# A change to a kernel

A Trainium2 kernel in raw Bass. Each change is traced through the code before it is run; then its result is given, and at the end why.

## The inputs

From the reference program:

~~~python
kernel_name = 'mk_perceiver_d1_seqx_r8_464c55'
~~~

The reference program's inputs, by name, type and shape:

~~~text
x: float32 [2, 32, 512]
ctx_4096: float32 [2, 512, 512]
L0_xattn_W_lin1: float32 [64, 256]
L0_xattn_b_lin1: float32 [64]
L0_xattn_W_lin2: float32 [64, 256]
L0_xattn_b_lin2: float32 [64]
L0_xattn_W_conv1: float32 [32, 64]
L0_xattn_W_conv2: float32 [64, 64]
L0_xattn_W_conv3: float32 [32, 128]
L0_attn_up_w: float32 [128, 512]
L0_attn_gate_w: float32 [128, 512]
L0_attn_local_point: float32 [128]
L0_attn_local_approx_output: float32 [512, 128]
L0_attn_fuse_weight: float32 [512, 128, 6]
L0_attn_discount_factor: float32 [6]
L0_attn_ffn_gate_w: float32 [1248, 512]
L0_attn_ffn_up_w: float32 [1248, 512]
L0_attn_ffn_down_w: float32 [512, 1248]
L0_ffn_weight: float32 [512, 512]
L0_ffn_lora_A: float32 [8, 512, 16]
L0_ffn_lora_B: float32 [8, 16, 512]
L0_ffn_gw1: float32 [32, 512]
L0_ffn_gb1: float32 [32]
L0_ffn_ln_gamma: float32 [32]
L0_ffn_ln_beta: float32 [32]
L0_ffn_gw2: float32 [8, 32]
L0_ffn_gb2: float32 [8]
~~~

## The kernel

This version passes the check below. Parts that the changes do not touch are left out, as marked.

~~~python
import concourse.bass as bass
from concourse import mybir
from contextlib import ExitStack
F32 = mybir.dt.float32
F16 = mybir.dt.float16
BF16 = mybir.dt.bfloat16
I32 = mybir.dt.int32
ALU = mybir.AluOpType
ACT = mybir.ActivationFunctionType
AX = mybir.AxisListType.X
P = 128
B, C, N = 2, 32, 512
K = 10
LEFT = K // 2
M = 4
BITS = 10
NK = N // P
PB = 3
SLOT = 32
BLOCKS = 43
PIECES = 4
PTS = BLOCKS * PB
PTS_LAST = N - (PIECES - 1) * PTS
COLS = BLOCKS * SLOT
NC = BLOCKS * K
STEPS = 2 * B * PIECES
PERMS = ([2, 0, 3, 1], [1, 3, 0, 2])
THIRDS = [(0, 16), (16, 16), (32, 11)]
FSW = LEFT + PIECES * PTS + K
OUT_CH = [C, 2 * C]
QBUF = 5
LINE = list(range(B * PIECES)) + [None] * 2 + list(range(B * PIECES, 2 * B * PIECES))
RANKS_LATER = [[0, 2, 4, 6, 8, 10], [1, 3, 5], [7, 12, 9, 14], [11, 13, 15]]
LATER_ORDER = sum(RANKS_LATER, [])
TAIL_AT = [LINE.index(PIECES * i + PIECES - 1) + 4 for i in range(2 * B)]
HALF_AT = [LINE.index(PIECES * i + 1) + 4 for i in range(B, 2 * B)]
CONV3_AT = LINE.index(2 * B * PIECES - 1) + 1
ROWS_AT = CONV3_AT + 2
FEATURES_AT = [1] + [t + 1 for t in TAIL_AT[:B]]
LAST_STEP = TAIL_AT[-1]
WINDOWS_AT = [[g for g in range(2, STEPS)
               if max(LINE.index(g) - (2 if g % PIECES else 1), 0 if g < PIECES else FEATURES_AT[g // PIECES - 1]) == t]
              for t in range(LAST_STEP + 1)]
def piece_at(t):
    return LINE[t] if 0 <= t < len(LINE) else None
def pieces_up_to(t):
    return sum(g is not None for g in LINE[:max(t + 1, 0)])
def fresh(t):
    ahead = piece_at(t + 1)
    return t in FEATURES_AT and ahead is not None and ahead == PIECES * (1 + FEATURES_AT.index(t))
def value_chunks(g):
    first = B * PIECES
    return 3 * min(g, first) + 6 * max(0, g - first)
F = 1248
FCH = [(i * P, min(P, F - i * P)) for i in range((F + P - 1) // P)]
NF = len(FCH)
FBANKS = [(0, 512, 0), (512, 512, 4), (1024, F - 1024, 8)]
S = 128
G = 6
E = 8
R = 16
T = B * C
CAP = int(3.0 * T / E)
EPS = 1e-5
SCALE = float(1.0 / 32 ** 0.5)
CONST_WIDTHS = [("own", PB), ("i10", K), ("negblk", P), ("posblk", P), ("eps", 1), ("nhalf", 1), ("point", 32),
                ("digit_w", 16), ("rep", P), ("mean0", P), ("mean1", P), ("ones", P), ("off", PB)]
CONST_AT = {name: (sum(w for _, w in CONST_WIDTHS[:i]), w) for i, (name, w) in enumerate(CONST_WIDTHS)}
CONST_W = sum(w for _, w in CONST_WIDTHS)
def gate_up(banks, j):
    n = FBANKS[j][1]
    if j == 2:
        return banks[6][0:T, 0:n], banks[6][0:T, n:2 * n]
    return banks[2 + 2 * j][0:T, 0:n], banks[3 + 2 * j][0:T, 0:n]
def perceiver_layer(nc, x, coords, consts, ident, wlin, wconv, blin, wc3, upgate, local, fuse, gate, up, ffn2a, ffn2b,
                    moe1, moe2, moe3, rowc, gw2, out):
    ctx = ExitStack()
    with ctx:
        def sb(name, shape, dt=F32):
            return ctx.enter_context(nc.sbuf_tensor(name, shape, dt))
        def sem(name):
            return ctx.enter_context(nc.semaphore(name))
        def view(t, p0, np_, off, dims):
            base = t[p0:p0 + np_, :]
            return bass.AP(base.tensor, base.offset + off, [list(base.ap[0])] + [list(d) for d in dims])
        cst = sb("cst", [P, CONST_W])
        def const(name):
            a, w = CONST_AT[name]
            return cst[:, a:a + w]
# ... lines 90 to 176 left out
        s_ps = ctx.enter_context(nc.psum_tensor("s_ps", [P, 3 * 512], F32))
        v_ps = ctx.enter_context(nc.psum_tensor("v_ps", [P, 2 * 512], F32))
        mt_ps = ctx.enter_context(nc.psum_tensor("mt_ps", [P, 512], F32))
        r_ps = ctx.enter_context(nc.psum_tensor("r_ps", [P, 512], F32))
        z_ps = ctx.enter_context(nc.psum_tensor("z_ps", [P, 512], F32))
        banks = [s_ps[:, 0:512], s_ps[:, 512:1024], s_ps[:, 1024:1536], v_ps[:, 0:512], v_ps[:, 512:1024],
                 mt_ps[:, :], r_ps[:, :], z_ps[:, :]]
        def later_bank_at(i):
            n = LATER_ORDER.index(i)
            return (0, 1, 2, 3, 4, 5)[n] if n < 6 else (3, 4, 5)[n % 3]
        def later_bank(i):
            return banks[later_bank_at(i)]
# ... lines 189 to 223 left out
        sorted_ready = sem("sorted_ready")
        fs_ready = sem("fs_ready")
        fold_ready = sem("fold_ready")
        fold_used = sem("fold_used")
# ... lines 228 to 234 left out
        mt_ready = sem("mt_ready")
        sub_ready = sem("sub_ready")
        exp_ready = sem("exp_ready")
        sum_ready = sem("sum_ready")
# ... lines 239 to 244 left out
        h_ready = sem("h_ready")
        hs_ready = sem("hs_ready")
        hs_used = sem("hs_used")
        gc_used = sem("gc_used")
# ... lines 249 to 285 left out
        def wait_features(eng, g):
            eng.wait_ge(fs_ready, 2 * (g // PIECES + 1))
            if g >= QBUF:
                eng.wait_ge(bd_act_ready, 2 * (g - QBUF + 1))
                eng.wait_ge(bd_dve_ready, 2 * (g - QBUF + 1))
                eng.wait_ge(v_ready, value_chunks(g - QBUF + 1))
        def windows_of(eng, g):
            lb, q = divmod(g, PIECES)
            b, first = lb % B, q * PTS
            near = view(fs, 0, P, b * FSW + first, [[PB, BLOCKS], [1, PB], [1, K]])
            mid = view(f4, 0, P, b * PIECES * PTS + first, [[PB, BLOCKS], [1, PB], [0, K]])
            dst = view(qc, 0, P, (g % QBUF) * COLS, [[SLOT, BLOCKS], [K, PB], [1, K]])
            return eng.tensor_tensor(dst, near, mid, ALU.subtract)
        def wait_windows(eng, g):
            lb, q = divmod(g, PIECES)
            if q:
                eng.wait_ge(q_ready, (PIECES - 1) * lb + q)
            else:
                eng.wait_ge(q_first_ready, lb + 1)
# ... lines 305 to 333 left out
        def _(pool):
            step = [0]
            def link(ins):
                step[0] += 1
                ins.then_inc(pool_step, 1)
                pool.wait_ge(pool_step, step[0])
# ... lines 340 to 352 left out
            def rstd(n, col, np_):
                pool.wait_ge(var_ready, n + 1)
                t, w = col
                link(pool.tensor_tensor(t, t, eps_of(np_, w), ALU.add))
                pool.tensor_tensor(t, t, half_of(np_, w), ALU.pow).then_inc(rstd_ready, 1)
            def eps_of(np_, w):
                return view(cst, 0, np_, CONST_AT["eps"][0], [[0, w]])
            def half_of(np_, w):
                return view(cst, 0, np_, CONST_AT["nhalf"][0], [[0, w]])
            def windows(g):
                wait_features(pool, g)
                windows_of(pool, g).then_inc(q_ready, 1)
            def spread_max(g):
                pool.wait_ge(max_ready, g + 1)
                if g >= 1:
                    pool.wait_ge(mt_ready, g)
                pool.tensor_tensor(view(md, 0, P, 0, [[K, BLOCKS], [1, K]]),
                                   view(mx, 0, P, 0, [[1, BLOCKS], [0, K]]),
                                   view(cst, 0, P, CONST_AT["i10"][0], [[0, BLOCKS], [1, K]]),
                                   ALU.mult).then_inc(md_ready, 1)
            rstd(0, (mv[0:C, 1:4:2], 2), C)
            pool.wait_ge(keys_ready, 1)
            for i in range(2 * M):
                at = CONST_AT["digit_w"][0] + (i % 2) * B * M + M + i // 2
                pool.tensor_scalar(lw[1][:, i * N:(i + 1) * N], src2, cst[:, at:at + 1], None, ALU.mult)\
                    .then_inc(late_weights_ready, 1)
            windows(1)
            for t in range(LAST_STEP + 1):
                if piece_at(t - 1) is not None:
                    spread_max(piece_at(t - 1))
                if t == ROWS_AT:
                    for i in range(2):
                        rstd(4 + i, (mv[0:C, 13:14], 1), C)
                if t in TAIL_AT:
                    rstd(6 if t == LAST_STEP else 1 + TAIL_AT.index(t), (mv[:, 3:4], 1), P)
                for g in WINDOWS_AT[t]:
                    if g % PIECES:
                        windows(g)
            for i in range(2):
                rstd(7 + i, (mv[0:C, 15:16], 1), C)
            rstd(9, (rst[:, 1:2], 1), T)
            rstd(10, (rst[:, 3:4], 1), T)
        @block.scalar
        def _(act):
            nc.scalar.preload_act_table_set("natural_log_exp_and_others")
            step = [0]
            def link(ins):
                step[0] += 1
                ins.then_inc(act_step, 1)
                act.wait_ge(act_step, step[0])
            counted = [0]
            def count_smaller(i, bank):
                n = counted[0]
                act.wait_ge(diff_a_ready, n + 1)
                if n >= 2:
                    act.wait_ge(counted_a, n - 1)
                act.activation(junk_sign[n % 2], bank, ACT.Sign, accum_out=sg[:, i:i + 1]).then_inc(counted_a, 1)
                counted[0] += 1
            def repeated_features(lb):
                b = lb % B
                act.wait_ge(rep_ready, lb + 1)
                if lb >= 2:
                    act.wait_ge(q_ready, (PIECES - 1) * (lb - 1))
                    act.wait_ge(q_first_ready, lb - 1)
                    act.wait_ge(centre_ready, lb - 1)
                at = b * PIECES * PTS
                act.activation(f4[:, at:at + N], r_ps[:, :], ACT.Copy).then_inc(rep_used, 1)
                link(act.activation(f16h[:], r_ps[:, :], ACT.Copy))
                act.activation(f16f[:, 0:N], f16h[:], ACT.Copy).then_inc(rep_used, 1)
            def sorted_features(lb):
                b = lb % B
                act.wait_ge(gathered, lb + 1)
                if lb == 0:
                    act.wait_ge(counted_a, 8 + len(RANKS_LATER[0]))
                act.activation(view(gs, 0, P, 0, [[P, NK], [1, M], [M, C]]),
                               view(z_ps, 0, P, 0, [[P, NK], [C, M], [1, C]]), ACT.Copy).then_inc(turned_ready, 1)
                act.wait_ge(sorted_ready, lb + 1)
                at = b * FSW
                act.activation(fs[:, at + LEFT:at + LEFT + N], z_ps[:, :], ACT.Copy).then_inc(fs_ready, 1)
                act.activation(fs[:, at + LEFT + N:at + FSW], view(z_ps, 0, P, N - 1, [[0, FSW - LEFT - N]]),
                               ACT.Copy).then_inc(fs_ready, 1)
            def centre_part(lb):
                b = lb % B
                act.wait_ge(centre_ready, lb + 1)
                if lb >= 2:
                    act.wait_ge(gc_used, lb - 1)
                w = 2 * PTS if lb >= B else PTS
                act.activation(gc[:, b * 2 * PTS:b * 2 * PTS + w], z_ps[:, 0:w], ACT.Copy).then_inc(gc_ready, 1)
            def front(g, h):
                wait_windows(act, g)
                if g >= 2:
                    act.wait_ge(s_ready, g - 1)
                act.activation(view(qbd, 32 * h, 32, (g % 2) * BLOCKS * P + 32 * h, [[P, BLOCKS], [1, SLOT]]),
                               view(qc, 32 * h, 32, (g % QBUF) * COLS, [[SLOT, BLOCKS], [1, SLOT]]),
                               ACT.Copy).then_inc(bd_act_ready, 1)
            def first_of_three(g):
                act.wait_ge(s_ready, g + 1)
                if g >= 2:
                    act.wait_ge(logit_ready, g - 1)
                o = CONST_AT["own"][0]
                act.activation(view(sc, 0, P, (g % 2) * NC, [[K, BLOCKS], [1, K]]),
                               view(s_ps, 0, P, 0, [[SLOT, BLOCKS], [1, K]]), ACT.Copy,
                               scale=cst[:, o:o + 1]).then_inc(part0_ready, 1)
            def exps(g):
                act.wait_ge(sub_ready, g + 1)
                if g >= 1:
                    act.wait_ge(sum_ready, g)
                act.activation(ex[:], sc[:, (g % 2) * NC:(g % 2) * NC + NC], ACT.Exp, scale=SCALE)\
                   .then_inc(exp_ready, 1)
            def logs(g):
                act.wait_ge(sum_ready, g + 1)
                if g >= 1:
                    act.wait_ge(logit_ready, g)
                act.activation(lr[:], r_ps[:, 0:NC], ACT.Ln).then_inc(log_ready, 1)
            def probabilities(g):
# ... lines 468 to 471 left out
                for j in range(PB):
                    act.activation(view(px, 0, P, (g % 2) * COLS + j * K, [[SLOT, BLOCKS], [1, K]]),
                                   view(pn, 0, P, 0, [[K, BLOCKS], [1, K]]), ACT.Exp,
                                   bias=cst[:, o + j:o + j + 1]).then_inc(spread_ready, 1)
            def evacuate(g, j):
                lb, q = divmod(g, PIECES)
                oc = OUT_CH[lb // B]
                side = P // oc
                t0, n = THIRDS[j]
                half = q // side if lb >= B else lb
                if lb >= B and q % side == 0 and j == 0:
                    act.wait_ge(hs_used, 2 * (lb - B) + 1 + half)
                p0 = oc * (q % side)
                act.wait_ge(h_ready, 3 * g + j + 1)
                o = half * PTS * K + t0 * PB * K
                act.activation(hs[p0:p0 + oc, o:o + n * PB * K], z_ps[p0:p0 + oc, 0:n * PB * K], ACT.Copy)\
                   .then_inc(hs_ready, 1)
            def rows_turned(b):
                act.wait_ge(xn_turned, b + 1)
                act.activation(xnT[:, :, b * C:b * C + C], view(banks[2], 0, P, b * C, [[T, NK], [1, C]]), ACT.Copy)\
                   .then_inc(xnT_ready, 1)
            for i in range(8):
                count_smaller(i, banks[2 * i % 8])
            act.wait_ge(pads_set, 11)
            repeated_features(0)
            for i in RANKS_LATER[0]:
                count_smaller(8 + i // 2, later_bank(i))
            sorted_features(0)
            centre_part(0)
            for i in RANKS_LATER[2]:
                if i % 2 == 0:
                    count_smaller(8 + i // 2, later_bank(i))
            for h in range(2):
                front(0, h)
            for t in range(LAST_STEP + 1):
                ahead, last, second, third = (piece_at(t + i) for i in (1, -1, -2, -3))
                feats = 1 + FEATURES_AT.index(t) if t in FEATURES_AT else None
                if feats and second is not None:
                    logs(second)
                if feats:
                    repeated_features(feats)
                if last is not None:
                    first_of_three(last)
                if not feats and second is not None:
                    logs(second)
                if not feats and third is not None:
                    evacuate(third, 0)
                    evacuate(third, 1)
                if second is not None:
                    probabilities(second)
                if ahead is not None and not fresh(t):
                    front(ahead, 0)
                if feats:
                    sorted_features(feats)
                if last is not None:
                    exps(last)
                if third is not None:
                    for j in range(0 if feats else 2, 3):
                        evacuate(third, j)
                if feats:
                    centre_part(feats)
                if ahead is not None and not fresh(t):
                    front(ahead, 1)
                if fresh(t):
                    for h in range(2):
                        front(ahead, h)
                if t == ROWS_AT:
                    rows_turned(0)
            rows_turned(1)
            act.wait_ge(ld_ffn, 80)
            act.activation(edf[:], local_sb[:, 1:1 + G], ACT.Exp, scale=-1.0).then_inc(edf_ready, 1)
            for j, (_, n, _) in enumerate(FBANKS):
                act.wait_ge(gu_ready, j + 1)
                if j >= 1:
                    act.wait_ge(gu_used, j)
                act.activation(sig[:, 0:n], gate_up(banks, j)[0], ACT.Exp, scale=-1.0).then_inc(gu_exp, 1)
            act.wait_ge(top_exp_in, 1)
            act.activation(mo[:, 200:201], mo[:, 199:200], ACT.Exp).then_inc(top_exp, 1)
        @block.vector
        def _(dve):
            step = [0]
            def link(ins):
                step[0] += 1
                ins.then_inc(dve_step, 1)
                dve.wait_ge(dve_step, step[0])
            def mark(ins):
                step[0] += 1
                ins.then_inc(dve_step, 1)
            def settle():
                dve.wait_ge(dve_step, step[0])
            v = dve
            norm = [0]
            def wait_rstd():
                norm[0] += 1
                dve.wait_ge(rstd_ready, norm[0])
# ... lines 567 to 569 left out
            link(v.tensor_reduce(hi, co_sb[:], AX, ALU.max))
            link(v.tensor_tensor(rng, hi, lo, ALU.subtract))
            link(v.tensor_scalar(rng, rng, 1e-6, None, ALU.add))
            link(v.reciprocal(rc, rng))
            link(v.tensor_scalar(sca, rc, float(2 ** BITS - 1), None, ALU.mult))
            v.tensor_scalar(co_sb[:], co_sb[:], lo, sca, ALU.subtract, ALU.mult).then_inc(scaled_co, 1)
            def ln_stats(src):
                for b in range(B):
                    link(v.bn_stats(bst[0:C, 6 * b:6 * b + 6], src[:, b, :]))
                    v.bn_aggr(mv[0:C, 2 * b:2 * b + 2], bst[0:C, 6 * b:6 * b + 6]).then_inc(
                        var_ready if b == B - 1 else dve_step, 1)
                    if b < B - 1:
                        step[0] += 1
                        dve.wait_ge(dve_step, step[0])
# ... lines 584 to 590 left out
            link(v.tensor_tensor(vg, vf, vq, ALU.is_gt))
            link(v.tensor_tensor(vf, vf, vg, ALU.subtract))
            link(v.tensor_scalar(vf, vf, 0.0, float(2 ** BITS - 1), ALU.max, ALU.min))
            def slot(i, n=1):
                return hx[:, 16 * i:16 * (i + n)]
            def slots(first, step_, n):
                return view(hx, 0, P, 16 * first, [[16 * step_, n], [1, 16]])
            def repeated(i, n):
                return view(hx, 0, P, 16 * i, [[0, n], [1, 16]])
# ... lines 600 to 627 left out
            X = [kx[:, 32 * (2 - c) + 16:32 * (2 - c) + 32] for c in range(3)]
# ... lines 629 to 679 left out
            def ln_apply(dst, src):
                wait_rstd()
                for b in range(B):
                    yield v.tensor_scalar(dst[:, b, :], src[:, b, :], mv[0:C, 2 * b:2 * b + 1],
                                          mv[0:C, 2 * b + 1:2 * b + 2], ALU.subtract, ALU.mult)
            for ins in ln_apply(ft[0], x_sb):
                ins.then_inc(ft_ready, 1)
            counted = [0]
            def count_below(i, bank):
                n = counted[0]
                dve.wait_ge(diff_d_ready, n + 1)
                if n >= 2:
                    dve.wait_ge(counted_d, n - 1)
                v.tensor_scalar(junk[n % 2], bank, 0.0, 0.0, ALU.is_lt, ALU.add,
                                accum_out=rk[:, i:i + 1]).then_inc(counted_d, 1)
                counted[0] += 1
# ... lines 696 to 708 left out
            def split(parts, rest, src):
                link(v.tensor_copy(parts[0], src))
                link(v.tensor_tensor(rest[0], src, parts[0], ALU.subtract))
                link(v.tensor_copy(parts[1], rest[0]))
                link(v.tensor_tensor(rest[1], rest[0], parts[1], ALU.subtract))
                return v.tensor_copy(parts[2], rest[1])
            def split_features(lb):
                dve.wait_ge(ft_turned, lb + 1)
                if lb >= 1:
                    dve.wait_ge(gathered, lb)
                split([fpartb[:, i * P:(i + 1) * P] for i in range(3)], [frest[:, i * P:(i + 1) * P] for i in range(2)],
                      z_ps[:, 0:P]).then_inc(parts_ready, 1)
            def split_weights():
                link(split([wparts[:, i * 96:(i + 1) * 96] for i in range(3)],
                           [frest[:, i * P:i * P + 96] for i in range(2)], wnb[:]))
                for half in range(3):
                    for h in range(4):
                        v.tensor_copy(view(wv, 32 * h, 32, half * 3 * P + 32 * h, [[P, 3], [1, 32]]),
                                      view(wparts, 32 * h, 32, 32 * half, [[96, 3], [1, 32]])).then_inc(wv_ready, 1)
            def turn_values(g, third):
                if g >= 2:
                    dve.wait_ge(h_ready, 3 * (g - 1))
                halves = 1 + g // (B * PIECES)
                oc = OUT_CH[g // (B * PIECES)]
                t0, n = THIRDS[third]
                for half in range(halves):
                    c = value_chunks(g) + halves * third + half
                    dve.wait_ge(v_ready, c + 1)
                    at = (g % 2) * 2 * COLS + t0 * oc + half * SLOT
                    v.transpose(view(vt, 0, P, at, [[oc, n], [1, SLOT]]), v_ps[:, (c % 2) * 512:(c % 2) * 512 + n * SLOT])\
                     .then_inc(vt_ready, 1)
            def compact(g):
                dve.wait_ge(part0_ready, g + 1)
                if g >= 1:
                    dve.wait_ge(md_ready, g)
                m0 = CONST_AT["own"][0]
                flat = view(sc, 0, P, (g % 2) * NC, [[K, BLOCKS], [1, K]])
                for j in (1, 2):
                    link(v.scalar_tensor_tensor(flat, view(s_ps, 0, P, j * K, [[SLOT, BLOCKS], [1, K]]),
                                                cst[:, m0 + j:m0 + j + 1], flat, ALU.mult, ALU.add))
                v.tensor_reduce(mx[:], flat, AX, ALU.max).then_inc(max_ready, 1)
            def subtract(g):
                dve.wait_ge(mt_ready, g + 1)
                own = sc[:, (g % 2) * NC:(g % 2) * NC + NC]
                v.tensor_tensor(own, own, mt_ps[:, 0:NC], ALU.add).then_inc(sub_ready, 1)
            def first_windows(g):
                b = g // PIECES % B
                wait_features(dve, g)
                link(windows_of(v, g))
                for i in range(LEFT):
                    w = LEFT - i
                    at = (g % QBUF) * COLS + (i // PB) * SLOT + (i % PB) * K
                    ins = v.tensor_tensor(view(qc, 0, P, at, [[1, w]]),
                                          view(fs, 0, P, b * FSW + LEFT + i + LEFT, [[0, w]]),
                                          view(f4, 0, P, b * PIECES * PTS + i, [[0, w]]), ALU.subtract)
                    if i < LEFT - 1:
                        mark(ins)
                settle()
                ins.then_inc(q_first_ready, 1)
            def front(g, h):
                wait_windows(dve, g)
                if g >= 2:
                    dve.wait_ge(s_ready, g - 1)
                v.tensor_copy(view(qbd, 32 * h, 32, (g % 2) * BLOCKS * P + 32 * h, [[P, BLOCKS], [1, SLOT]]),
                              view(qc, 32 * h, 32, (g % QBUF) * COLS, [[SLOT, BLOCKS], [1, SLOT]]))\
                 .then_inc(bd_dve_ready, 1)
            def logits(g):
                dve.wait_ge(log_ready, g + 1)
                if g >= 1:
                    dve.wait_ge(spread_ready, 3 * g)
                v.scalar_tensor_tensor(pn[:], sc[:, (g % 2) * NC:(g % 2) * NC + NC], SCALE, lr[:], ALU.mult,
                                       ALU.subtract).then_inc(logit_ready, 1)
            def records(layer, half, width, split_, short):
                last = half == layer
                for i in range(split_):
                    a = half * width + i * width // split_
                    z = half * width + (short if last and i == split_ - 1 else (i + 1) * width // split_)
                    yield P, a, z
                if last:
                    yield P - OUT_CH[layer], half * width + short, (half + 1) * width
            def tail_half(lb, half):
                l = lb // B
                if half == 0:
                    dve.wait_ge(ft_ready, 2 + lb)
                dve.wait_ge(hs_ready, 3 * PIECES * (lb + 1) - (6 if half < l else 0))
                at = (half if l else lb) * PTS * K
                pts = slice(half * PTS, half * PTS + PTS)
# ... lines 796 to 804 left out
                dve.wait_ge(hs_used, lb + 1 if l == 0 else 2 * (lb - 1) + half + 1)
            def tail(lb):
                l, b = divmod(lb, B)
                halves = 1 + l
                w = halves * PTS
                dve.wait_ge(gc_ready, lb + 1)
                centre = gc[:, b * 2 * PTS:b * 2 * PTS + w]
                tail_half(lb, l)
                link(v.tensor_scalar(hb[:, 0:w], hb[:, 0:w], 1.0 / K, None, ALU.mult))
                link(v.tensor_tensor(hu[:, 0:w], hb[:, 0:w], centre, ALU.add))
                for j, t in enumerate((hb, hu)):
                    n = 0
                    for half in range(halves):
                        for np_, a, z in records(l, half, PTS, 1, PTS_LAST):
                            mark(v.bn_stats(bsm[0:np_, 18 * j + 6 * n:18 * j + 6 * n + 6], t[0:np_, a:z]))
                            n += 1
                settle()
                mark(v.bn_aggr(mv[:, 10:12], bsm[:, 18:18 + 6 * n]))
                mark(v.bn_aggr(mv[:, 8:10], bsm[:, 0:6 * n]))
                link(v.bn_aggr(mv[:, 0:2], bst[:, 0:6 * (3 * halves + 1)]))
                v.tensor_copy(mv[:, 2:3], mv[:, 10:11]).then_inc(stat_in, 1)
                link(v.tensor_tensor(mv[:, 1:2], mv[:, 1:2], mv[:, 9:10], ALU.subtract))
                mark(v.tensor_tensor(mv[:, 1:2], mv[:, 1:2], mv[:, 11:12], ALU.add))
                link(v.tensor_tensor(hm[:, 0:w], hm[:, 0:w], centre, ALU.add))
                v.tensor_scalar(hm[:, 0:w], hm[:, 0:w], bv_sb[:, l:l + 1], None, ALU.add).then_inc(gc_used, 1)
            def tail_mean(lb):
                dve.wait_ge(stat_mean, 2 * lb + 1)
                link(v.tensor_copy(mv[:, 4:5], mt_ps[:, 440:441]))
                link(v.tensor_tensor(mv[:, 5:6], mv[:, 10:11], mv[:, 4:5], ALU.subtract))
                v.scalar_tensor_tensor(mv[:, 2:3], mv[:, 5:6], mv[:, 5:6], mv[:, 1:2], ALU.mult, ALU.add)\
                 .then_inc(stat_in, 1)
            def tail_variance(lb):
                dve.wait_ge(stat_mean, 2 * lb + 2)
                v.tensor_copy(mv[:, 3:4], mt_ps[:, 440:441]).then_inc(var_ready, 1)
                link(v.tensor_tensor(mv[:, 4:5], mv[:, 4:5], bv_sb[:, lb // B:lb // B + 1], ALU.add))
            def tail_norm(lb):
                l, b = divmod(lb, B)
                w = (1 + l) * PTS
                wait_rstd()
                link(v.tensor_scalar(hn[:, 0:w], hm[:, 0:w], mv[:, 4:5], mv[:, 3:4], ALU.subtract, ALU.mult))
                oc = OUT_CH[l]
                for q in range(PIECES):
                    p0 = 32 * q if l == 0 else 64 * (q % 2)
                    o = 0 if l == 0 else (q // 2) * PTS
                    n = PTS if q < PIECES - 1 else PTS_LAST
                    src = hn[p0:p0 + oc, o:o + n]
                    ins = v.scalar_tensor_tensor(ft[l + 1][:, b, q * PTS:q * PTS + n], src, 0.2, src,
                                                 ALU.mult, ALU.max)
                    if q < PIECES - 1:
                        mark(ins)
                settle()
                ins.then_inc(ft_ready, 1)
            dve.wait_ge(pads_set, 6)
            one_hot(0)
            split_features(0)
            split_weights()
            for i in RANKS_LATER[1]:
# ... lines 862 to 870 left out
            one_hot(1)
            def row_stats(src, at):
                link(v.bn_stats(rst[0:C, 4:10], src))
                v.bn_aggr(mv[0:C, at:at + 2], rst[0:C, 4:10]).then_inc(var_ready, 1)
            def rows(b):
                dve.wait_ge(h3_ready, b + 1)
                h, x_, at = h3[:, b, :], x1[:, b, :], 12 + 2 * b
                mean, root = mv[0:C, at:at + 1], mv[0:C, at + 1:at + 2]
                row_stats(banks[b][0:C, :], at)
                wait_rstd()
                link(v.tensor_scalar(h, banks[b][0:C, :], mean, root, ALU.subtract, ALU.mult))
                link(v.scalar_tensor_tensor(h, h, 0.2, h, ALU.mult, ALU.max))
                link(v.tensor_tensor(x_, x_sb[:, b, :], h, ALU.add))
                row_stats(x_, at)
                mark(v.tensor_copy(xr[C * b:C * b + C, :], x_))
                wait_rstd()
                v.tensor_scalar(h, x_, mean, root, ALU.subtract, ALU.mult).then_inc(xn_ready, 1)
            for t in range(LAST_STEP + 1):
                ahead, last, second = (piece_at(t + i) for i in (1, -1, -2))
                lb = TAIL_AT.index(t) if t in TAIL_AT else None
                if t in FEATURES_AT:
                    split_features(1 + FEATURES_AT.index(t))
                if last is not None:
                    compact(last)
                if second is not None:
                    logits(second)
                for third in range(3):
                    if second is not None:
                        turn_values(second, third)
                    if third != 1:
                        continue
                    if last is not None:
                        subtract(last)
                    if t in HALF_AT:
                        tail_half(B + HALF_AT.index(t), 0)
                    if lb is not None:
                        tail(lb)
                        tail_mean(lb)
                if lb is not None:
                    tail_variance(lb)
                for g in WINDOWS_AT[t]:
                    if g % PIECES == 0:
                        first_windows(g)
                if ahead is not None and not fresh(t):
                    front(ahead, 2)
                    front(ahead, 3)
                if lb is not None:
                    tail_norm(lb)
                if fresh(t):
                    front(ahead, 2)
                    front(ahead, 3)
                if t == ROWS_AT:
                    rows(0)
            rows(1)
            dve.wait_ge(gp_ready, 1)
            dve.wait_ge(edf_ready, 1)
            col = [gp[:, i * T:(i + 1) * T] for i in range(12)]
            up, delta, power, keep, tmp = col[0], col[1], col[2], col[3], col[4:4 + G]
            link(v.tensor_copy(up, banks[0][:, 0:T]))
            link(v.tensor_scalar(delta, banks[1][:, 0:T], local_sb[:, 0:1], None, ALU.subtract))
            link(v.scalar_tensor_tensor(keep, delta, -2.5, up, ALU.is_ge, ALU.mult))
            link(v.scalar_tensor_tensor(keep, delta, 2.5, keep, ALU.is_le, ALU.mult))
            link(v.tensor_copy(power, delta))
            for m in range(G):
                if m:
                    link(v.tensor_tensor(power, power, delta, ALU.mult))
                ins = v.scalar_tensor_tensor(tmp[m], power, edf[:, m:m + 1], up if m < 4 else keep,
# ... lines 938 to 966 left out
            wait_rstd()
            v.tensor_scalar(xn2, x2, rst[:, 0:1], rst[:, 1:2], ALU.subtract, ALU.mult).then_inc(xn2_ready, 1)
            dve.wait_ge(xn2_turned, 1)
            v.tensor_copy(xnT, view(v_ps, 0, P, 0, [[T, NK], [1, T]])).then_inc(xn2T_ready, 1)
# ... lines 971 to 976 left out
            wait_rstd()
            link(v.tensor_scalar(h, h, rst[:, 2:3], rst[:, 3:4], ALU.subtract, ALU.mult))
            link(v.tensor_tensor(h, h, gam, ALU.mult))
            link(v.tensor_tensor(h, h, bet, ALU.add))
# ... lines 981 to 999 left out
            v.tensor_copy(mo[:, 110:126], one).then_inc(picks_ready, 1)
            v.tensor_tensor(mo[:, 199:200], top[:, 1:2], top[:, 0:1], ALU.subtract).then_inc(top_exp_in, 1)
            dve.wait_ge(top_exp, 1)
            link(v.tensor_scalar(mo[:, 201:202], mo[:, 200:201], 1.0, None, ALU.add))
# ... lines 1004 to 1019 left out
        def _(pe):
# ... lines 1021 to 1039 left out
            def differences(b, m, k, bank):
                pe.wait_ge((weights_ready, late_weights_ready)[b], 2 * m + 2)
                for part in range(2):
                    at = (2 * m + part) * N + k * P
                    last = mm(bank, lw[b][:, at:at + P], rhs2[:], start=part == 0, stop=part == 1)
                return last
            for i in range(16):
                if i >= 8:
                    if i % 2 == 0:
                        pe.wait_ge(counted_a, (i - 8) // 2 + 1)
                    else:
                        pe.wait_ge(counted_d, (i - 8) // 2 + 1)
                differences(0, *divmod(i, NK), banks[i % 8]).then_inc(diff_d_ready if i % 2 else diff_a_ready, 1)
            pe.wait_ge(counted_a, 8)
            pe.wait_ge(counted_d, 8)
            def turn_features(lb):
                l, b = divmod(lb, B)
                pe.wait_ge(ft_ready, lb + 1)
                if lb >= 1:
                    pe.wait_ge(gc_ready, lb)
                if lb >= 2:
                    pe.wait_ge(hs_ready, 3 * pieces_up_to(FEATURES_AT[lb - 1] - 4))
                for k in range(NK):
                    last = pe.transpose(z_ps[:, k * C:(k + 1) * C], ft[l][:, b, k * P:(k + 1) * P],
                                        id_sb[0:C, 0:C])
                last.then_inc(ft_turned, 1)
            def repeat_features(lb):
                l, b = divmod(lb, B)
                if lb >= 2:
                    pe.wait_ge(log_ready, pieces_up_to(FEATURES_AT[lb - 1] - 2))
                mm(r_ps[:, :], const("rep")[0:C, :], ft[l][:, b, :], start=True, stop=True).then_inc(rep_ready, 1)
            def gather(lb):
                l, b = divmod(lb, B)
                pe.wait_ge(parts_ready, lb + 1)
                if lb < 2:
                    pe.wait_ge(onehot_ready, 16 * (b + 1))
                for pt in range(NK):
                    for m in range(M):
                        n = 0
                        for k in range(NK):
                            o = ((b * NK + k) * M + PERMS[l][m]) * N + pt * P
                            for part in range(3):
                                last = mm(z_ps[:, pt * P + m * C:pt * P + (m + 1) * C], oh[:, o:o + P],
                                          fpartb[:, part * P + k * C:part * P + (k + 1) * C],
                                          start=n == 0, stop=n == 3 * NK - 1)
                                n += 1
                last.then_inc(gathered, 1)
            def sort_features(lb):
                pe.wait_ge(turned_ready, lb + 1)
                for k in range(NK):
                    last = pe.transpose(z_ps[:, k * P:(k + 1) * P], gs[:, k * P:(k + 1) * P], id_sb[:, :])
                last.then_inc(sorted_ready, 1)
            def centre(lb):
                l = lb // B
                if lb >= 2:
                    pe.wait_ge(hs_ready, 3 * pieces_up_to(FEATURES_AT[lb - 1] - 3))
                pe.wait_ge(rep_used, 2 * (lb + 1))
                pe.wait_ge(fs_ready, 2 * (lb + 1))
                oc = OUT_CH[l]
                side = P // oc
                for q in range(PIECES):
                    p0, o = oc * (q % side), (q // side) * PTS
                    last = mm(z_ps[p0:p0 + oc, o:o + PTS], wn_sb[:, l, 0:oc], f16f[:, q * PTS:(q + 1) * PTS],
                              start=True, stop=True)
                last.then_inc(centre_ready, 1)
            def scores(g):
                pe.wait_ge(bd_act_ready, 2 * (g + 1))
                pe.wait_ge(bd_dve_ready, 2 * (g + 1))
                if g >= 1:
                    pe.wait_ge(max_ready, g)
                d, o = (g % 2) * BLOCKS * P, (g % QBUF) * COLS
                for t in range(BLOCKS):
                    last = mm(s_ps[:, t * SLOT:t * SLOT + PB * K], qbd[:, d + t * P:d + (t + 1) * P],
                              qc[:, o + t * SLOT:o + t * SLOT + PB * K], start=True, stop=True)
                last.then_inc(s_ready, 1)
            def row_max(g):
                pe.wait_ge(md_ready, g + 1)
                if g >= 1:
                    pe.wait_ge(sub_ready, g)
                mm(mt_ps[:, 0:NC], negones, md[:], start=True, stop=True).then_inc(mt_ready, 1)
            def row_sum(g):
                pe.wait_ge(exp_ready, g + 1)
                if g >= 1:
                    pe.wait_ge(log_ready, g)
                at = LINE.index(g) + 1
                if at in FEATURES_AT:
                    pe.wait_ge(rep_used, 2 * (2 + FEATURES_AT.index(at)))
                mm(r_ps[:, 0:NC], posones, ex[:], start=True, stop=True).then_inc(sum_ready, 1)
            def project(g, i):
# ... lines 1129 to 1134 left out
                if c >= 2:
                    pe.wait_ge(vt_ready, c - 1)
                variant = 0 if halves == 1 else 1 + half
                for part in range(3):
                    w = (variant * 3 + part) * P
                    o = (g % QBUF) * COLS + t0 * SLOT
                    last = mm(v_ps[:, (c % 2) * 512:(c % 2) * 512 + n * SLOT], wv[:, w:w + P],
                              qc[:, o:o + n * SLOT], start=part == 0, stop=part == 2)
                last.then_inc(v_ready, 1)
            def attend(g, j):
                lb, q = divmod(g, PIECES)
                l = lb // B
                oc = OUT_CH[l]
                p0 = oc * (q % (P // oc))
                i = 3 * g + j
                at = LINE.index(g) + 3
                if j == 0:
                    pe.wait_ge(spread_ready, 3 * (g + 1))
                    pe.wait_ge(vt_ready, value_chunks(g + 1))
                    pe.wait_ge(gc_ready, 1 + sum(t_ < at for t_ in FEATURES_AT))
                if j == 0 and at in FEATURES_AT:
                    pe.wait_ge(fs_ready, 2 * (2 + FEATURES_AT.index(at)))
                if i >= 1:
                    pe.wait_ge(hs_ready, i)
                t0, n = THIRDS[j]
                for t in range(n):
                    w = vt[:, (g % 2) * 2 * COLS + (t0 + t) * oc:(g % 2) * 2 * COLS + (t0 + t + 1) * oc]
                    a = (g % 2) * COLS + (t0 + t) * SLOT
                    last = mm(z_ps[p0:p0 + oc, t * PB * K:(t + 1) * PB * K], w, px[:, a:a + PB * K],
                              start=True, stop=True)
                last.then_inc(h_ready, 1)
            def conv3(b, parts):
                pe.wait_ge(ft_ready, 5 + (2 in parts and b))
                for j in parts:
                    kk = 64 if j == 2 else 32
                    last = mm(banks[b][0:C, :], wc3_sb[0:kk, j, :], ft[j][0:kk, b, :], start=j == 0, stop=j == 2)
                if 2 in parts:
                    last.then_inc(h3_ready, 1)
            def turn_rows(b):
                pe.wait_ge(xn_ready, b + 1)
                if b:
                    pe.wait_ge(xnT_ready, 1)
                for k in range(NK):
                    last = pe.transpose(banks[2][:, k * T + b * C:k * T + b * C + C], h3[:, b, k * P:(k + 1) * P],
                                        id_sb[0:C, 0:C])
                last.then_inc(xn_turned, 1)
            def average(lb, r):
                pe.wait_ge(stat_in, 2 * lb + r + 1)
                mm(mt_ps[:, 440:441], const(f"mean{lb // B}"), mv[:, 2:3], start=True, stop=True)\
                    .then_inc(stat_mean, 1)
            def later_differences(part):
                for i in RANKS_LATER[part]:
                    n = LATER_ORDER.index(i)
                    before = [j for j in LATER_ORDER[:n] if later_bank_at(j) == later_bank_at(i)]
                    if before:
                        same = [j for j in LATER_ORDER[:LATER_ORDER.index(before[-1]) + 1] if j % 2 == before[-1] % 2]
                        pe.wait_ge(counted_d if before[-1] % 2 else counted_a, 8 + len(same))
                    differences(1, *divmod(i, NK), later_bank(i)).then_inc(diff_d_ready if i % 2 else diff_a_ready, 1)
            turn_features(0)
            repeat_features(0)
            later_differences(0)
            gather(0)
            later_differences(1)
            sort_features(0)
            centre(0)
            later_differences(2)
            pe.wait_ge(wv_ready, 12)
            for t in range(LAST_STEP + 1):
                now, last, second, third = (piece_at(t - i) for i in range(4))
                feats = 1 + FEATURES_AT.index(t) if t in FEATURES_AT else None
                def values(j):
                    if second is not None:
                        halves = 1 + second // (B * PIECES)
                        for i in range(halves * j, halves * j + halves):
                            project(second, i)
                def outputs(j):
                    if third is not None:
                        attend(third, j)
                if feats:
                    turn_features(feats)
                    repeat_features(feats)
                    values(0)
                    values(1)
                    gather(feats)
                    if last is not None:
                        row_max(last)
                    sort_features(feats)
                    outputs(0)
                    values(2)
                    outputs(1)
                    outputs(2)
                else:
                    outputs(0)
                    values(0)
                    outputs(1)
                    values(1)
                    if last is not None:
                        row_max(last)
                    outputs(2)
                    values(2)
                if t in TAIL_AT:
                    if last is not None:
                        pe.wait_ge(sub_ready, last + 1)
                    average(TAIL_AT.index(t), 0)
                if last is not None:
                    row_sum(last)
                if t in TAIL_AT:
                    average(TAIL_AT.index(t), 1)
                if now == 0:
                    pe.wait_ge(counted_a, 16)
                if now is not None:
                    scores(now)
                if now == 0:
                    later_differences(3)
                    pe.wait_ge(counted_d, 16)
                if feats:
                    centre(feats)
                if t == CONV3_AT:
                    pe.wait_ge(max_ready, STEPS)
                if t == CONV3_AT + 1:
                    conv3(0, [0, 1, 2])
                if t == ROWS_AT:
                    conv3(1, [0, 1])
                    turn_rows(0)
            conv3(1, [2])
            turn_rows(1)
            pe.wait_ge(xnT_ready, 2)
            pe.wait_ge(ld_ffn, 80)
# ... lines 1263 to 1267 left out
            def hidden(j):
                f0, n, _ = FBANKS[j]
                for which, bank in enumerate(gate_up(banks, j)):
                    for k in range(NK):
                        w = up_sb[:, k * F + f0:k * F + f0 + n] if which else gate_sb[:, k, f0:f0 + n]
                        last = mm(bank, xnT[:, k, :], w, start=k == 0, stop=k == NK - 1)
                last.then_inc(gu_ready, 1)
# ... lines 1275 to 1317 left out
            def main_product(k):
                mm(z_ps[0:T, :], xnT[:, k, :], moe2_sb[:, k * N:(k + 1) * N], start=k == 0, stop=False)
# ... lines 1320 to 1370 left out
def kernel(**inputs):
# ... lines 1372 to 1375 left out
    def chunks(w):
        return w.reshape(-1, P, w.shape[1]).transpose(1, 0, 2).reshape(P, -1)
    def rows(v):
        return np.broadcast_to(v, (T, v.shape[0]))
# ... lines 1380 to 1386 left out
    laid = {
# ... lines 1388 to 1392 left out
        "wconv": np.stack([np.tile(a["L0_xattn_W_conv1"].T, (1, 4)), np.tile(a["L0_xattn_W_conv2"].T, (1, 2))], axis=1),
# ... lines 1394 to 1412 left out
    for name, value in laid.items():
        value = np.ascontiguousarray(value)
        arrays[f"in_{name}"] = value
        args[name] = nc.dram_tensor(f"in_{name}", value.shape, mybir.dt.from_np(value.dtype), kind="ExternalInput").ap()
    out = nc.dram_tensor("out_x", (T, N), F32, kind="ExternalOutput").ap()
# ... lines 1418 to 1421 left out
~~~

## The check

Each version is built for the chip and then run in the instruction-level simulator with its race detector on. The run must end, and the outputs must be finite and agree with the reference within bounds. A version can fail by a data race, a semaphore race, a deadlock, NaN or inf, wrong values, a read of memory that it has not written, or a refusal by the build. The simulator fills memory that was never written with NaN and refuses most reads of bytes that still belong to an earlier tile.

## Change 1, to the kernel above

~~~diff
--- before.py
+++ after.py
@@ -29,14 +29,14 @@
 FSW = LEFT + PIECES * PTS + K
 OUT_CH = [C, 2 * C]
 QBUF = 5
-LINE = list(range(B * PIECES)) + [None] * 2 + list(range(B * PIECES, 2 * B * PIECES))
+LINE = list(range(2 * B * PIECES))
 RANKS_LATER = [[0, 2, 4, 6, 8, 10], [1, 3, 5], [7, 12, 9, 14], [11, 13, 15]]
 LATER_ORDER = sum(RANKS_LATER, [])
 TAIL_AT = [LINE.index(PIECES * i + PIECES - 1) + 4 for i in range(2 * B)]
 HALF_AT = [LINE.index(PIECES * i + 1) + 4 for i in range(B, 2 * B)]
 CONV3_AT = LINE.index(2 * B * PIECES - 1) + 1
 ROWS_AT = CONV3_AT + 2
-FEATURES_AT = [1] + [t + 1 for t in TAIL_AT[:B]]
+FEATURES_AT = [1] + TAIL_AT[:B]
 LAST_STEP = TAIL_AT[-1]
 WINDOWS_AT = [[g for g in range(2, STEPS)
                if max(LINE.index(g) - (2 if g % PIECES else 1), 0 if g < PIECES else FEATURES_AT[g // PIECES - 1]) == t]
@@ -378,13 +378,15 @@
                     .then_inc(late_weights_ready, 1)
             windows(1)
             for t in range(LAST_STEP + 1):
-                if piece_at(t - 1) is not None:
+                if piece_at(t - 1) is not None and t not in TAIL_AT[:B]:
                     spread_max(piece_at(t - 1))
                 if t == ROWS_AT:
                     for i in range(2):
                         rstd(4 + i, (mv[0:C, 13:14], 1), C)
                 if t in TAIL_AT:
                     rstd(6 if t == LAST_STEP else 1 + TAIL_AT.index(t), (mv[:, 3:4], 1), P)
+                if t in TAIL_AT[:B]:
+                    spread_max(piece_at(t - 1))
                 for g in WINDOWS_AT[t]:
                     if g % PIECES:
                         windows(g)
@@ -506,15 +508,11 @@
             for t in range(LAST_STEP + 1):
                 ahead, last, second, third = (piece_at(t + i) for i in (1, -1, -2, -3))
                 feats = 1 + FEATURES_AT.index(t) if t in FEATURES_AT else None
-                if feats and second is not None:
-                    logs(second)
-                if feats:
-                    repeated_features(feats)
                 if last is not None:
                     first_of_three(last)
-                if not feats and second is not None:
+                if second is not None:
                     logs(second)
-                if not feats and third is not None:
+                if third is not None:
                     evacuate(third, 0)
                     evacuate(third, 1)
                 if second is not None:
@@ -522,14 +520,16 @@
                 if ahead is not None and not fresh(t):
                     front(ahead, 0)
                 if feats:
+                    if third is not None:
+                        evacuate(third, 2)
+                    repeated_features(feats)
                     sorted_features(feats)
                 if last is not None:
                     exps(last)
-                if third is not None:
-                    for j in range(0 if feats else 2, 3):
-                        evacuate(third, j)
                 if feats:
                     centre_part(feats)
+                elif third is not None:
+                    evacuate(third, 2)
                 if ahead is not None and not fresh(t):
                     front(ahead, 1)
                 if fresh(t):
@@ -888,17 +888,27 @@
             for t in range(LAST_STEP + 1):
                 ahead, last, second = (piece_at(t + i) for i in (1, -1, -2))
                 lb = TAIL_AT.index(t) if t in TAIL_AT else None
-                if t in FEATURES_AT:
+                if t in TAIL_AT[:B]:
+                    tail(lb)
+                    logits(second)
+                    tail_mean(lb)
+                    turn_values(second, 0)
+                    tail_variance(lb)
+                    turn_values(second, 1)
+                    tail_norm(lb)
                     split_features(1 + FEATURES_AT.index(t))
-                if last is not None:
                     compact(last)
-                if second is not None:
-                    logits(second)
-                for third in range(3):
+                    turn_values(second, 2)
+                    subtract(last)
+                else:
+                    if t in FEATURES_AT:
+                        split_features(1 + FEATURES_AT.index(t))
+                    if last is not None:
+                        compact(last)
                     if second is not None:
-                        turn_values(second, third)
-                    if third != 1:
-                        continue
+                        logits(second)
+                        turn_values(second, 0)
+                        turn_values(second, 1)
                     if last is not None:
                         subtract(last)
                     if t in HALF_AT:
@@ -906,15 +916,17 @@
                     if lb is not None:
                         tail(lb)
                         tail_mean(lb)
-                if lb is not None:
-                    tail_variance(lb)
+                    if second is not None:
+                        turn_values(second, 2)
+                    if lb is not None:
+                        tail_variance(lb)
                 for g in WINDOWS_AT[t]:
                     if g % PIECES == 0:
                         first_windows(g)
                 if ahead is not None and not fresh(t):
                     front(ahead, 2)
                     front(ahead, 3)
-                if lb is not None:
+                if lb is not None and t not in TAIL_AT[:B]:
                     tail_norm(lb)
                 if fresh(t):
                     front(ahead, 2)
@@ -1058,7 +1070,7 @@
                 if lb >= 1:
                     pe.wait_ge(gc_ready, lb)
                 if lb >= 2:
-                    pe.wait_ge(hs_ready, 3 * pieces_up_to(FEATURES_AT[lb - 1] - 4))
+                    pe.wait_ge(hs_ready, 3 * pieces_up_to(FEATURES_AT[lb - 1] - 3))
                 for k in range(NK):
                     last = pe.transpose(z_ps[:, k * C:(k + 1) * C], ft[l][:, b, k * P:(k + 1) * P],
                                         id_sb[0:C, 0:C])
@@ -1091,8 +1103,6 @@
                 last.then_inc(sorted_ready, 1)
             def centre(lb):
                 l = lb // B
-                if lb >= 2:
-                    pe.wait_ge(hs_ready, 3 * pieces_up_to(FEATURES_AT[lb - 1] - 3))
                 pe.wait_ge(rep_used, 2 * (lb + 1))
                 pe.wait_ge(fs_ready, 2 * (lb + 1))
                 oc = OUT_CH[l]
@@ -1152,8 +1162,6 @@
                     pe.wait_ge(spread_ready, 3 * (g + 1))
                     pe.wait_ge(vt_ready, value_chunks(g + 1))
                     pe.wait_ge(gc_ready, 1 + sum(t_ < at for t_ in FEATURES_AT))
-                if j == 0 and at in FEATURES_AT:
-                    pe.wait_ge(fs_ready, 2 * (2 + FEATURES_AT.index(at)))
                 if i >= 1:
                     pe.wait_ge(hs_ready, i)
                 t0, n = THIRDS[j]
@@ -1210,36 +1218,37 @@
                 def outputs(j):
                     if third is not None:
                         attend(third, j)
+                tail = TAIL_AT.index(t) if t in TAIL_AT else None
+                outputs(0)
+                values(0)
+                outputs(1)
+                values(1)
                 if feats:
+                    if tail is not None:
+                        average(tail, 0)
+                    outputs(2)
+                    values(2)
+                    if tail is not None:
+                        average(tail, 1)
                     turn_features(feats)
                     repeat_features(feats)
-                    values(0)
-                    values(1)
                     gather(feats)
                     if last is not None:
                         row_max(last)
                     sort_features(feats)
-                    outputs(0)
-                    values(2)
-                    outputs(1)
-                    outputs(2)
                 else:
-                    outputs(0)
-                    values(0)
-                    outputs(1)
-                    values(1)
                     if last is not None:
                         row_max(last)
                     outputs(2)
                     values(2)
-                if t in TAIL_AT:
-                    if last is not None:
-                        pe.wait_ge(sub_ready, last + 1)
-                    average(TAIL_AT.index(t), 0)
+                    if tail is not None:
+                        if last is not None:
+                            pe.wait_ge(sub_ready, last + 1)
+                        average(tail, 0)
                 if last is not None:
                     row_sum(last)
-                if t in TAIL_AT:
-                    average(TAIL_AT.index(t), 1)
+                if tail is not None and not feats:
+                    average(tail, 1)
                 if now == 0:
                     pe.wait_ge(counted_a, 16)
                 if now is not None:
~~~

### Trace

1. The diff, in order.
   - `LINE` loses its two `None` entries; `FEATURES_AT` becomes `[1] + TAIL_AT[:B]`. All step tables shift.
   - Pool: at `TAIL_AT[:B]`, `spread_max` (mx, md, `md_ready`) moves after `rstd` (`var_ready`, `rstd_ready`).
   - ACT: `logs` is now always after `first_of_three`. On feature steps `evacuate(third, ·)` moves ahead of `repeated_features` and `sorted_features` (z_ps, r_ps, f4, f16f, fs).
   - DVE: at `TAIL_AT[:B]` there is a new order of tail, logits, turn_values, split_features, compact and subtract (mt_ps, v_ps, z_ps, mv).
   - PE: the `hs_ready` count in `turn_features` uses `- 3`; waits are dropped from `centre` (`hs_ready`) and `attend` (`fs_ready`).
   - PE loop: outputs and values come first. On feature steps the averages come before `turn_features`, without the `sub_ready` wait.

2. Tables. LINE = 0..15. TAIL_AT = [3+4, 7+4, 11+4, 15+4] = [7, 11, 15, 19]. FEATURES_AT = [1, 7, 11]. HALF_AT = [13, 17], CONV3_AT = 16, ROWS_AT = 18, LAST_STEP = 19. `fresh(7)` holds because the piece ahead is 8 = 4·2; `fresh(11)` holds with 12 = 4·3. `fresh(1)` fails. WINDOWS_AT puts 8 and 9 at 7, and 12 and 13 at 11. Pool's rstd order is 1, 2, 3 (t = 7, 11, 15), then 4 and 5 (18), then 6 (19), which matches DVE's order.

3. First feature step, t = 1 (last = 0, second and third None). PE runs turn_features(1), repeat_features(1), gather(1), row_max(0), sort_features(1), row_sum(0), scores(1), centre(1). DVE takes the else branch: split_features(1), compact(0), subtract(0). ACT's `first_of_three(0)` needs only `s_ready` 1 from t = 0. `row_sum(0)` waits `rep_used` 4, reached by `repeated_features(1)` ahead of `exps(0)`. This step drains.

4. Step t = 7 (now 7, last 6, second 5, third 4). Does the tail-first order on DVE stall PE? Here halves = 1 + 5//8 = 1, so piece 5 has chunks 15, 16 and 17. `if c >= 2: pe.wait_ge(vt_ready, c - 1)` gives 14, 15 and 16. The first two are met by `turn_values(4, ·)` at t = 6. PE therefore passes values(0) and values(1) and reaches `average(0, 0)`, which DVE's `tail_mean(0)` needs. DVE then runs `turn_values(5, 0)`, making vt_ready 16, and PE passes values(2) and `average(0, 1)`. tail_variance, rstd(1) and tail_norm follow. The piece closes through `ins.then_inc(ft_ready, 1)` in `tail_norm`.

5. Rest of t = 7. `turn_features(2)` waits hs_ready 3·pieces_up_to(4) = 15, so z_ps is free of evacuations 0..4; ACT does `evacuate(4, 2)` before the feature work. `gather(2)` waits parts_ready 3 from split_features. `row_max(6)` waits md_ready 7, from spread_max(6) after compact(6). `sort_features`, `exps(6)`, `row_sum(6)`, `scores(7)` and `centre(2)` follow without a cycle.

6. Removed waits. Can `average(0, 0)` write mt_ps while `subtract(5)` reads that bank? PE's `row_sum(5)` at t = 6 waited `exp_ready` 6, and `exps(5)` waited `sub_ready` 6, so the read is over. Can `centre(2)` overwrite unevacuated z_ps? The `turn_features` wait of 15 precedes it on PE. Can `attend(5, 0)` at t = 8 overwrite z_ps still being read? It waits gc_ready 1 + 2 = 3, after centre_part(2). Each closes.

7. Step t = 11 (now 11, last 10, second 9, third 8). Does step 4 carry over? Now halves = 1 + 9//8 = 2. value_chunks(9) = 3·8 + 6·1 = 30, so piece 9 has chunks 30..35. The line setting c in `project` is left out, but `turn_values` waits `v_ready` at c + 1 with c = value_chunks(g) + halves·third + half, v_ready counts one per project, and the printed loop projects `halves * j` onward in the same order.
   - values(0): chunks 30 and 31 wait vt_ready 29 and 30, met by `turn_values(8, 2)`, the last one at t = 10.
   - values(1): chunks 32 and 33 wait vt_ready 31 and 32. Those counts come only from `turn_values(9, 0)`.

8. Where does DVE issue `turn_values(9, 0)`? t = 11 is in TAIL_AT[:B], so the order is `tail(lb)`, `logits(second)`, `tail_mean(lb)`, `turn_values(second, 0)`. With lb = 1, `tail_mean` begins `dve.wait_ge(stat_mean, 2 * lb + 1)`, that is 3. stat_mean stands at 2 after the averages of tail 0. The third increment is on the matmul of `average(1, 0)`. PE's order is `outputs(0)`, `values(0)`, `outputs(1)`, `values(1)`, and only then `average(tail, 0)`. PE holds at chunk 32 for vt_ready 31, while DVE holds ahead of the instruction that would produce it. An explicit wait blocks each instruction stream, and the Trainium skill states that engines have their own streams, synchronised only by semaphores. Nothing else increments `stat_mean` or `vt_ready`.

9. Does anything break the cycle, or stop the machine earlier? tail(1) can finish: hs_ready 24 comes from pieces 0..7, the last evacuated at t = 10, and gc_ready 2 is long met. logits(9) waits log_ready 10 and spread_ready 27; ACT's logs(9) comes after first_of_three(10), fed by scores(10) at t = 10. So DVE does arrive at the stat_mean wait. On PE, attend(8, 0) and (8, 1) need hs_ready 24 and 25, and ACT's `evacuate(8, 0)` needs hs_used 1, given by tail 0. PE does arrive at chunk 32. Steps 8 to 10 use the else branch, where `turn_values(second, 0)` and `(second, 1)` precede any averaging wait, so two-chunk values drain there. In the version before the change, LINE had None at index 9, so no projection of second ran at step 11.

10. Later steps. t = 15 and 19 are outside TAIL_AT[:B] and keep turn_values 0 and 1 before tail_mean; they are not reached. conv3 at 17 and rows at 18 keep their distance from the end of LINE.

11. Weighing: no race or wrong value was found up to t = 10. At t = 11 the wait for vt_ready 31 on PE and the wait for stat_mean 3 on DVE each depend on the other, on every schedule. One-chunk pieces hide this at t = 7; two-chunk pieces expose it. The forecast is a hang.

Verdict before the run: it deadlocks (chance of passing: 3 in 100).

### Result

The version deadlocked.

~~~text
DeadlockException: Deadlock detected!
simulate(): machine quiescent with 46 timeline(s) still parked — deadlock:
  core 0 I-1570: parked on SemWait { wait: SyncWait { sync_type: semaphore, id: 163, ant_name: Some("stat_mean"), wait_mode: sem_ge_imm, wait_value: Some(3), wait_reg: None }, receive_overhead_ns: 7 }
  core 0 I-175: parked on SemWait { wait: SyncWait { sync_type: semaphore, id: 125, ant_name: Some("var_ready"), wait_mode: sem_ge_imm, wait_value: Some(3), wait_reg: None }, receive_overhead_ns: 35 }
  core 0 I-4006: parked on SemWait { wait: SyncWait { sync_type: semaphore, id: 155, ant_name: Some("vt_ready"), wait_mode: sem_ge_imm, wait_value: Some(31), wait_reg: None }, receive_overhead_ns: 29 }
[cut]
~~~

## Trying a fix

Steps 7 and 8 of the trace found this: DVE's tail_mean(1) is parked on stat_mean 3 and PE's chunk 33 or 32 on vt_ready 31, here chunk 32, while Pool's var_ready 3 follows from it. The same slip sits behind it: values(2) needs vt_ready 34 while tail_variance waits for stat_mean 4. Both pairs are reordered.

~~~diff
--- before.py
+++ after.py
@@ -892,8 +892,8 @@
                     tail(lb)
                     logits(second)
+                    turn_values(second, 0)
                     tail_mean(lb)
-                    turn_values(second, 0)
+                    turn_values(second, 1)
                     tail_variance(lb)
-                    turn_values(second, 1)
                     tail_norm(lb)
                     split_features(1 + FEATURES_AT.index(t))
~~~

At t = 11 values(0) feeds turn_values(9, 0), which brings vt_ready to 32 and frees values(1) and the first average. Then turn_values(9, 1) brings 34 and frees values(2) and the second average. At t = 7 the one-chunk counts also close. The steps after t = 11 have not run yet. A race from the dropped waits or a fault in left-out lines could still show, but the printed counts for later tails and rows hold. Chance of passing: 85 in 100.

The patched version passed the check.

The run confirms that the swapped DVE order passes all steps, the later tails and rows included; it was not run on a chip. The patch cures both wait pairs and gives up only `tail_mean` ahead of `turn_values(second, 0)` and `tail_variance` ahead of `turn_values(second, 1)`. Neither swap was tested alone. "PE's chunk 33 or 32 on vt_ready 31" is wrong for 33: `c - 1` makes chunk 33 wait for 32. No other printed place needs mending.

## Why change 1 failed

What decides is that a wait holds back all that its engine issues later, so the transposes that PE's `values` need must come ahead of the DVE wait for an average that PE issues after those values. That follows from the code's waits and from the rule of separate engine streams that step 8 takes from the Trainium skill. Before the change, DVE issued `turn_values` 0 and 1 ahead of `tail_mean(lb)`. A chip would hang too (not run).

The trace in hindsight. The trace's forecast was right, and for the reported cause; steps 7 and 8 decided it. Recounted: TAIL_AT, chunks 30 to 35, `hs_ready` 15 and 24, and `gc_ready` 3 all hold.

The trace stopped at the first cycle and did not mention the one behind it, `values(2)` against `average(1, 1)`. Step 7 rested on the left-out assignment of c in `project`; the parked value supports it. Step 9 took `hs_used` from a partly left-out `tail_half`. The failing run confirms that DVE reached `tail_mean(1)`, but it does not reach the later steps. The patched version runs them, and it keeps the waits of step 6 removed.

To carry over. When the order of a producer or of a consumer is changed around a two-slot buffer, list each engine's waits in issue order for the step with the most chunks per piece, since one-chunk steps can drain where two-chunk steps lock. After breaking one cycle, recheck the next wait pair in the same step.
